# A change to a kernel

A Trainium2 kernel in raw Bass. Each change is traced through the code before it is run; then its result is given, and at the end why.

## The inputs

From the reference program:

~~~python
kernel_name = 'mk_cond_resid_d4_seqx_r8_0c6b38'
~~~

The reference program's inputs, by name, type and shape:

~~~text
x: float32 [32, 32, 256]
itok_B_0_7: int32 [32]
fside_8xS_0: float32 [8, 32]
itok_B_1_198: int32 [32]
itok_Bx257_0_4111: int32 [32, 257]
itok_B_37_3939: int32 [32]
itok_B_0_6: int32 [32]
L0_cond_weights: float32 [8, 32, 32]
L1_cond_weights: float32 [200, 32, 32]
L2_cond_Wq: float32 [256, 256]
L2_cond_Wk: float32 [128, 256]
L2_cond_Wv: float32 [128, 256]
L2_cond_Wo: float32 [256, 256]
L2_cond_q_norm_scale: float32 [32]
L2_cond_k_norm_scale: float32 [32]
L2_cond_k_blocks: float32 [4112, 4, 16, 32]
L2_cond_v_blocks: float32 [4112, 4, 16, 32]
L3_cond_W: float32 [256, 256]
L3_cond_A: float32 [8, 16, 256]
L3_cond_Bm: float32 [8, 256, 16]
L3_cond_scalings: float32 [8]
~~~

## The kernel

This version passes the check below. Parts that the changes do not touch are left out, as marked.

~~~python
import concourse.bass as bass
from concourse import mybir
from contextlib import ExitStack
import numpy as np
B, T, D = 32, 32, 256
TOK = B * T
NT = TOK // 128
BT = 128 // T
S0, S1 = 8, 200
H, G, HD = 8, 4, 32
BLK, WIN, NBLK = 16, 128, 257
NPOOL = 16 * NBLK
# ... lines 13 to 21 stand in the diff
EPS = 1e-6
BIG = float(2.0 ** 100)
MAGIC = 1.5 * 2.0 ** 23
# ... lines 25 to 33 stand in the diff
    for name, n in table:
# ... lines 35 to 39 left out
def constants():
    p = np.arange(128)
# ... lines 42 to 55 stand in the diff
    v["index"] = p[:, None]
    inv = 1.0 / np.float32(10000.0) ** (np.arange(16, dtype=np.float32) / np.float32(16))
    v["inv_freq"] = np.repeat(inv[None].astype(np.float32), 128, 0)
# ... lines 59 to 65 stand in the diff
    c = np.arange(NKEY)
# ... lines 67 to 70 left out
def build(nc, x, index_rows, fside, table, w0, w1, wqkvT_in, woT_in, norm_scales, kblocks, vblocks, w3T_in,
          aT_in, bT_in, scaling_rows, const_a, const_b, out):
    f32, bf16, i32 = mybir.dt.float32, mybir.dt.bfloat16, mybir.dt.int32
# ... lines 74 to 80 stand in the diff
    ctx = ExitStack()
    with ctx:
        def sb(name, shape, dt=f32):
            return ctx.enter_context(nc.sbuf_tensor(name, shape, dt))
        def sem(name):
            return ctx.enter_context(nc.semaphore(name))
        ca = sb("ca", [128, WA])
        cb = sb("cb", [128, WB])
        def A_(name):
            return ca[:, AT_A[name][0]:AT_A[name][1]]
        def B_(name):
            return cb[:, AT_B[name][0]:AT_B[name][1]]
        ident = B_("ident")
        vec_i = sb("vec_i", [128, 4, B], i32)
        vec = sb("vec", [128, 4, B])
        tokv = sb("tokv", [128, 4, NT])
# ... lines 97 to 109 stand in the diff
        wlive = sb("wlive", [128, 8])
        dead = sb("dead", [128, 8])
        hot = sb("hot", [S0, B])
        bias_all = sb("bias_all", [128, NT, BT])
        bias = sb("bias", [128, NT])
        tok = sb("tok", [128, 6, NT])
        pos = sb("pos", [128, 2 * NT])
        nscale = sb("nscale", [128, 2, HD])
# ... lines 118 to 124 stand in the diff
        w0_sb = sb("w0_sb", [128, 2, 32])
        subj = sb("subj", [128, 2, B])
        xs = sb("xs", [128, NT, D])
# ... lines 128 to 136 stand in the diff
        sq_a = sb("sq_a", [128, NT // 2, 384])
        ra = sb("ra", [128, 2, 12, HD])
# ... lines 139 to 153 stand in the diff
        xT = kt[:, 0:2048].rearrange("p (c t) -> p c t", c=2)
        xTo = kt[:, 2048:4096].rearrange("p (c o b i) -> p c o b i", c=2, o=BLK, b=B)
        perm = kt[:, 4096:5120].rearrange("p (n q) -> p n q", n=NT)
        sq_b = kt[:, 4096:4096 + NT // 2 * 384].rearrange("p (n q) -> p n q", n=NT // 2)
# ... lines 158 to 163 stand in the diff
        rtmp = eq[:, 0:RT * B].rearrange("p (j b) -> p j b", j=RT)
# ... lines 165 to 169 left out
        vz, kzc = kz, vraw
        NP = 4
        masks = sb("masks", [128, B, NKEY], bf16)
# ... lines 173 to 182 left out
        QT = QT_.rearrange("p (b q) -> p b q", b=B)
# ... lines 184 to 193 left out
        low = [ctx.enter_context(nc.psum_tensor(f"bank{i}", [128, 512], f32)) for i in range(3)]
        wide = ctx.enter_context(nc.psum_tensor("bank34", [128, 2, 512], f32))
        high = [ctx.enter_context(nc.psum_tensor(f"bank{i}", [128, 512], f32)) for i in range(5, 8)]
        bank = low + [wide[:, 0, :], wide[:, 1, :]] + high
# ... lines 198 to 202 left out
        s_small = sem("s_small")
# ... lines 204 to 217 stand in the diff
        v_bd = sem("v_bd")
        v_angles = sem("v_angles")
        v_mask = sem("v_mask")
        v_blk = sem("v_blk")
        v_oh = sem("v_oh")
        v_keep = sem("v_keep")
        v_x1 = sem("v_x1")
# ... lines 225 to 234 stand in the diff
        v_max = sem("v_max")
# ... lines 236 to 238 left out
        v_xam = sem("v_xam")
# ... lines 240 to 252 stand in the diff
        a_x3t = sem("a_x3t")
        a_trig = sem("a_trig")
        a_wrow = sem("a_wrow")
# ... lines 256 to 258 left out
        a_z = sem("a_z")
        a_dist = sem("a_dist")
        a_qt = sem("a_qt")
        a_t1 = sem("a_t1")
# ... lines 263 to 267 left out
        p_l1 = sem("p_l1")
        p_xt = sem("p_xt")
        p_idx = sem("p_idx")
        p_z = sem("p_z")
        p_qt = sem("p_qt")
        p_t1 = sem("p_t1")
# ... lines 274 to 278 left out
        p_x3t = sem("p_x3t")
# ... lines 280 to 285 stand in the diff
        Z_BANK = [4, 5, 6]
        QT_BANK = [0, 1]
        T1_BANK = [2, 3, 7, 4, 5, 6]
        S_BANK = [0, 1, 2]
# ... lines 290 to 292 left out
        def adapter_bank(n):
# ... lines 294 to 314 stand in the diff
            sp.dma_start(vec_i[:, :, :], index_rows.partition_broadcast(128)).then_inc(s_vec, 16)
            sp.dma_start(ca[:, :], const_a).then_inc(s_ca, 16)
# ... lines 317 to 323 left out
            sp.dma_start(nscale[:, :, :], norm_scales.partition_broadcast(128)).then_inc(s_small, 16)
            sp.dma_start(scal[:, :], scaling_rows).then_inc(s_small, 16)
# ... lines 326 to 332 stand in the diff
                sp.dma_start(out_rows[:, n, :], xs[:, n, :]).then_inc(s_out, 16)
            sp.wait_ge(s_out, 16 * NT)
        @block.gpsimd
        def _(pool):
# ... lines 337 to 375 stand in the diff
                for g in range(2):
                    pool.tensor_scalar(P[:, b % NP, g, :], P[:, b % NP, g, :], rinv[:, b, g:g + 1], 1.0,
# ... lines 378 to 385 stand in the diff
                    .then_inc(a_perm, 1)
            act.wait_ge(a_perm, NT)
# ... lines 388 to 403 stand in the diff
                                     bank[XT_BANK[n % 2]][:, 0:256].rearrange("p (c t) -> p c t", c=2),
                                     ACT.Copy).then_inc(a_xt, 1)
# ... lines 406 to 418 stand in the diff
                act.wait_ge(p_qt, n + 1)
                src = bank[QT_BANK[n % 2]][:, 0:256].rearrange("p (h b t) -> p b h t", h=2, b=BT)
                dst = QT[:, BT * n:BT * n + BT, :].rearrange("p b (h t) -> p b h t", h=2)
                nc.scalar.activation(dst, src, ACT.Copy).then_inc(a_qt, 1)
            def root(m):
# ... lines 424 to 438 stand in the diff
                    root(n // 2 - 2)
                act.wait_ge(p_z, n + 1)
                z = bank[Z_BANK[n % 3]]
                nc.scalar.activation(squares(n, 1), z[:, 0:384].unsqueeze(1), ACT.Square).then_inc(a_sq, 1)
# ... lines 443 to 467 stand in the diff
                act.wait_ge(p_t1, k + 1)
                nc.scalar.activation(t1_dst(k), t1_src(k), ACT.Copy).then_inc(a_t1, 1)
# ... lines 470 to 499 left out
        def _(dve):
            V = nc.vector
            chain = [0]
            def link(ins):
                chain[0] += 1
                ins.then_inc(v_chain, 1)
                dve.wait_ge(v_chain, chain[0])
            def blocks_of(dst, src):
                link(V.tensor_scalar(dst, src, (1.0 - BLK) / 2, 1.0 / BLK, ALU.add, ALU.mult))
                link(V.tensor_scalar(dst, dst, MAGIC, None, ALU.add))
                link(V.tensor_scalar(dst, dst, MAGIC, None, ALU.subtract))
# ... lines 511 to 514 left out
                                 A_("batch_in_tile").unsqueeze(1).unsqueeze(1).broadcast_to([128, 4, NT, BT]),
                                 ALU.mult))
            link(V.tensor_reduce(tokv[:, :, :], pick4[:, :, :, :], AX.X, ALU.add))
            link(V.tensor_scalar(idx1f[:, :], tokv[:, 1, :], 32.0, A_("channel"), ALU.mult, ALU.add))
            V.tensor_copy(idx1[:, :], idx1f[:, :]).then_inc(v_idx1, 1)
            for k in range(2):
                picked = V.tensor_scalar(subj[:, k, :], vec[:, 0, :], A_("subject")[:, k:k + 1], None, ALU.is_equal)
# ... lines 522 to 528 left out
            V.tensor_scalar(hot[:, :], vec[0:S0, 0, :], A_("index")[0:S0, :], None, ALU.is_equal).then_inc(v_hot, 1)
            link(V.tensor_tensor(rtmp[:, :, :], A_("read_batch").rearrange("p (j b) -> p j b", j=RT),
                                 vec[:, 2, :].unsqueeze(1).broadcast_to([128, RT, B]), ALU.mult))
            link(V.tensor_reduce(rkv[:, 0, :], rtmp[:, :, :], AX.X, ALU.add))
# ... lines 533 to 547 stand in the diff
                                src.unsqueeze(2).broadcast_to([128, 4, BT, 32]),
                                A_("batch_in_tile").unsqueeze(1).unsqueeze(3).broadcast_to([128, 4, BT, 32]),
                                ALU.mult).then_inc(v_bd, 1)
            def picked_weights(h):
# ... lines 552 to 575 stand in the diff
                    V.scalar_tensor_tensor(xs[:, n, :], bank[L0_BANK[g % 2]][:, 256 * (n % 2):256 * (n % 2) + 256],
                                           bias[:, n:n + 1], xs[:, n, :], ALU.add, ALU.add).then_inc(v_x1, 1)
            def add_mix1(g):
                dve.wait_ge(p_l1, g + 1)
                V.tensor_tensor(xs[:, 2 * g:2 * g + 2, :],
# ... lines 581 to 601 stand in the diff
                turned = V.tensor_scalar(turn[:, k, :, :], ang[:, :, :], float(1 / (2 * np.pi)), 0.25 * k,
                                         ALU.mult, ALU.add)
# ... lines 604 to 625 stand in the diff
            link(reduced)
            link(V.scalar_tensor_tensor(red[:, :, :, :], turn[:, :, :, :], -TWO_PI_LO, red[:, :, :, :],
                                        ALU.mult, ALU.add))
# ... lines 629 to 646 stand in the diff
                t = slice(NT * k, NT * k + NT)
                for f, (dst, sc) in enumerate(((rope_s, nsign), (rope_c, nscale))):
                    last = V.tensor_tensor(
# ... lines 650 to 654 left out
            def sum_squares(m):
# ... lines 656 to 671 stand in the diff
                if m >= 1:
                    dve.wait_ge(v_rope, 2 * m)
# ... lines 674 to 680 left out
# ... lines 681 to 691 stand in the diff
# ... lines 692 to 699 left out
                rotated.then_inc(v_rope, 1)
# ... lines 701 to 715 stand in the diff
# ... lines 716 to 720 left out
            def pick_adapter(n):
                dve.wait_ge(p_xa, n + 1)
                V.tensor_tensor(xam[:, :].rearrange("p (b t) -> p b t", b=BT),
                                adapter_bank(n)[:, 256:384].rearrange("p (b t) -> p b t", b=BT),
                                amask[:, BT * n:BT * n + BT].unsqueeze(2).broadcast_to([128, BT, T]),
                                ALU.mult).then_inc(v_xam, 1)
# ... lines 727 to 736 stand in the diff
# ... lines 737 to 756 left out
        def _(pe):
# ... lines 758 to 771 left out
            M(bank[2][:, 0:B], fside_sb[:, :, :].rearrange("s a d -> s (a d)"), hot[:, :], start=True, stop=True)\
# ... lines 773 to 785 stand in the diff
# ... lines 786 to 789 left out
                    else:
# ... lines 791 to 798 stand in the diff
                    last.then_inc(done, 1)
# ... lines 800 to 812 left out
            def queries(n):
                pe.wait_ge(v_rope, 2 * (n // 2) + 1)
                if n >= 2:
                    pe.wait_ge(a_qt, n - 1)
                for h in range(2):
                    last = X(bank[QT_BANK[n % 2]][:, 128 * h:128 * h + 128],
                             qr[:, n, 128 * h:128 * h + 128], ident)
                last.then_inc(p_qt, 1)
# ... lines 821 to 840 stand in the diff
# ... lines 841 to 843 left out
                for c in range(2):
# ... lines 845 to 874 stand in the diff
                for g in range(G):
                    last = M(bank[S_BANK[(2 * b + g // 2) % 3]][64 * (g % 2):64 * (g % 2) + 64, 0:NKEY],
                             QT[32 * g:32 * g + 32, b, :], KT[32 * g:32 * g + 32, b, :], start=True, stop=True,
                             tile_position=(32 * g, 64 * (g % 2)))
# ... lines 879 to 963 left out
        args.append(nc.dram_tensor(name, a.shape, _mybir.dt.from_np(a.dtype), kind="ExternalInput").ap())
# ... lines 965 to 988 left out
~~~

## The check

Each version is built for the chip and then run in the instruction-level simulator with its race detector on. The run must end, and the outputs must be finite and agree with the reference within bounds. A version can fail by a data race, a semaphore race, a deadlock, NaN or inf, wrong values, a read of memory that it has not written, or a refusal by the build. The simulator fills memory that was never written with NaN and refuses most reads of bytes that still belong to an earlier tile. The race detector takes semaphore waits and drains, with what follows from them, as order. Queue order serves between TensorE's matmuls and transposes, except in the row-tile case below; on another engine it does not order a compute instruction's write after an earlier compute instruction's read, whatever the distance. It also counts as data races, when nothing orders them, two engines on one PSUM bank and 32-partition quadrant, reads included; two matmuls from different row tiles of one tiling mode into one bank and quadrant; and two Pool instructions in which different Q7 cores both read or both write the same 16 partitions, the cores being counted from each operand's start partition. A wait on an engine's compute instruction covers its earlier compute instructions. Most reads of SBUF or PSUM bytes last written under another tensor's name are refused, padding included.

## Change 1, to the kernel above

~~~diff
--- before.py
+++ after.py
@@ -13,9 +13,9 @@
 NSLOT = (WIN - 1 + T + BLK - 2) // BLK + 1
 NKEY = NSLOT * BLK
 HK = NKEY // 2
-BR = 128 // NSLOT
-RT = (B + BR - 1) // BR
-RP = [min(BR, B - j * BR) * NSLOT for j in range(RT)]
+RT = 3
+RP = [112, 112, 128]
+RO = [0, 112, 224]
 NR = B * NSLOT
 NA, RANK = 8, 16
 SCALE = 256.0 ** -0.5
@@ -25,9 +25,9 @@
 TWO_PI_HI = 6.28125
 TWO_PI_LO = float(2 * np.pi - 6.28125)
 PI_SAFE = 3.1415925
-COLS_A = [("batch_in_tile", BT), ("channel", 1), ("read_batch", RT * B), ("slot", RT), ("read_row", RT),
-          ("write_batch", B), ("half", 1), ("write_row", 1), ("offset", 8), ("code", 1), ("adapter", 1),
-          ("index", 1), ("inv_freq", 16), ("half_sign", 32), ("subject", 2), ("same_channel", 32), ("other_parity", 2)]
+COLS_A = [("batch_in_tile", BT), ("channel", 1), ("read_batch", RT * B), ("slot", RT),
+          ("write_batch", B), ("half", 1), ("offset", 8), ("code", 1), ("adapter", 1),
+          ("index", 1), ("inv_freq", 16), ("half_sign", 32), ("subject", 2), ("same_channel", 32)]
 COLS_B = [("ident", 128), ("iota", 128), ("later", 128), ("distance", NKEY)]
 def columns(table):
     at, out = 0, {}
@@ -42,14 +42,13 @@
     v = {}
     v["batch_in_tile"] = (p[:, None] // T == np.arange(BT)[None]).astype(np.float32)
     v["channel"] = (p % 32)[:, None]
-    rb = np.arange(RT)[None] * BR + p[:, None] // NSLOT
+    row = np.array(RO)[None] + p[:, None]
+    rb = row // NSLOT
     v["read_batch"] = (rb[:, :, None] == np.arange(B)[None, None]).reshape(128, -1)
-    v["slot"] = np.repeat((p % NSLOT)[:, None], RT, 1)
-    v["read_row"] = rb * NBLK
+    v["slot"] = row % NSLOT
     wb = (p % 64) // 2
     v["write_batch"] = wb[:, None] == np.arange(B)[None]
     v["half"] = (p % 2)[:, None]
-    v["write_row"] = (wb * NBLK)[:, None]
     v["offset"] = 2 * np.arange(8)[None] + (p // 64)[:, None]
     v["code"] = ((p // T) * 2 + (p % T) // 16)[:, None]
     v["adapter"] = (p // RANK)[:, None]
@@ -59,7 +58,6 @@
     v["half_sign"] = np.repeat(np.where(np.arange(32) < 16, 1.0, -1.0)[None], 128, 0)
     v["subject"] = p[:, None] // 32 + 4 * np.arange(2)[None]
     v["same_channel"] = (p[:, None] % 32) == np.arange(32)[None]
-    v["other_parity"] = np.where((p // 64)[:, None] == np.arange(2)[None], 0.0, -100000.0)
     v["ident"] = p[:, None] == p[None]
     v["iota"] = np.repeat(p[None], 128, 0)
     v["later"] = (p[None] > p[:, None]) & (p[None] // 64 == p[:, None] // 64)
@@ -74,7 +72,6 @@
     ALU, ACT, AX = mybir.AluOpType, mybir.ActivationFunctionType, mybir.AxisListType
     x_rows = x.rearrange("(n b) t d -> (b t) n d", b=BT)
     out_rows = out.rearrange("(n b) t d -> (b t) n d", b=BT)
-    table_rows = table.rearrange("b (n o) -> (b n) o", o=1)
     w1_rows = w1.rearrange("s c d -> (s c) d")
     k_rows = kblocks.rearrange("n g o d -> n (g o d)")
     v_rows = vblocks.rearrange("n g o d -> n (g o d)")
@@ -97,13 +94,10 @@
         idx1f = sb("idx1f", [128, NT])
         idx1 = sb("idx1", [128, NT], i32)
         rkv = sb("rkv", [128, 4, RT])
-        ridx = sb("ridx", [128, RT], i32)
         rblk_i = sb("rblk_i", [128, RT], i32)
         rblk = sb("rblk", [128, RT])
         wtmp = sb("wtmp", [128, B])
         wkv = sb("wkv", [128, 8])
-        widx = sb("widx", [128, 2], i32)
-        wtab_i = sb("wtab_i", [128, 2], i32)
         wtab = sb("wtab", [128, 4])
         wrap = sb("wrap", [128, 8])
         wblk = sb("wblk", [128, 8])
@@ -118,7 +112,10 @@
         nsign = sb("nsign", [128, 2, HD])
         rope_c = sb("rope_c", [128, 2 * NT, HD])
         rope_s = sb("rope_s", [128, 2 * NT, HD])
-        mid = sb("mid", [128, 4, B])
+        mid = sb("mid", [128, 4, NT])
+        wg = sb("wg", [128, NT, 32])
+        trig = sb("trig", [128, 2, 2 * NT, 16])
+        kept = sb("kept", [128, NR])
         fside_sb = sb("fside_sb", [S0, BT, HD])
         scal = sb("scal", [128, 1])
         amask = sb("amask", [128, B])
@@ -128,9 +125,6 @@
         kz = sb("kz", [128, RT, BLK * 128])
         early = kz[:, :, :].rearrange("p j n -> p (j n)")
         bd = early[:, 0:2048].rearrange("p (m n q) -> p m n q", m=2, n=NT)
-        wg = early[:, 2048:2304].rearrange("p (n d) -> p n d", n=NT)
-        trig = early[:, 2304:2816].rearrange("p (k n i) -> p k n i", k=2, n=2 * NT)
-        kept = early[0:BLK, 2816:2816 + NR]
         wqkvT = sb("wqkvT", [128, 2, 512])
         w3T = sb("w3T", [128, 2, D])
         abT = sb("abT", [128, 512])
@@ -139,15 +133,13 @@
         rb = sb("rb", [128, 2, 12, HD])
         ss = sb("ss", [128, 3, NT, 12])
         eps = sb("eps", [128, 1])
-        strip = sb("strip", [128, 2 * BLK - 1], bf16)
-        wlive16 = sb("wlive16", [128, BLK])
+        strip = sb("strip", [128, 34])
         qr = sb("qr", [128, NT, D])
         new = sb("new", [128, 8, 2, 128])
         kraw = sb("kraw", [128, RT, BLK * 128])
         vraw = sb("vraw", [128, RT, BLK * 128])
         keep = sb("keep", [128, RT, BLK])
-        parts = sb("parts", [128, 3, NT, 2, 128], bf16)
-        OH = sb("OH", [128, BLK, NR], bf16)
+        OH = sb("OH", [128, NT, NR])
         KT = sb("KT", [128, B, NKEY])
         VT = sb("VT", [128, B, NKEY])
         kt = KT[:, :, :].rearrange("p b c -> p (b c)")
@@ -158,6 +150,10 @@
         def squares(n, count):
             return (sq_a, sq_b)[n // (NT // 2)][:, n % (NT // 2):n % (NT // 2) + count, :]
         vflat = VT[:, :, :].rearrange("p b c -> p (b c)")
+        seen = kt[:, 0:4 * NBLK].bitcast(i32).rearrange("p (j n) -> p j n", j=4)
+        iota = kt[:, 4 * NBLK:5 * NBLK]
+        found = kt[:, 5 * NBLK:6 * NBLK]
+        tile_masks = vflat[:, 0:NT * NKEY // 2].bitcast(bf16).rearrange("p (n c) -> p n c", n=NT)
         wrow = vflat[:, 1024:2048]
         eq = vflat[:, 2048:3072]
         rrow = vflat[:, 3456:3456 + NR]
@@ -204,14 +200,15 @@
         s_wqkv = sem("s_wqkv")
         s_w3 = sem("s_w3")
         s_g1 = sem("s_g1")
-        s_rt = sem("s_rt")
-        s_wt = sem("s_wt")
-        s_k = sem("s_k")
-        s_v = sem("s_v")
+        s_tab = sem("s_tab")
+        s_mask = sem("s_mask")
+        s_k = [sem(f"s_k{j}") for j in range(RT)]
+        s_v = [sem(f"s_v{j}") for j in range(RT)]
         s_out = sem("s_out")
         v_idx1 = sem("v_idx1")
         v_pick0 = sem("v_pick0")
-        v_idxt = sem("v_idxt")
+        v_rblk = sem("v_rblk")
+        g_iota = sem("g_iota")
         v_hot = sem("v_hot")
         v_column = sem("v_column")
         a_perm = sem("a_perm")
@@ -225,10 +222,6 @@
         v_x2 = sem("v_x2")
         v_zread = sem("v_zread")
         v_sums = sem("v_sums")
-        a_first = [sem("a_first_k"), sem("a_first_v")]
-        v_rest = [sem("v_rest_k"), sem("v_rest_v")]
-        a_second = [sem("a_second_k"), sem("a_second_v")]
-        v_third = [sem("v_third_k"), sem("v_third_v")]
         v_mid = sem("v_mid")
         g_mask = sem("g_mask")
         v_rope = sem("v_rope")
@@ -240,13 +233,11 @@
         v_fin = sem("v_fin")
         v_chain = sem("v_chain")
         g_ones = sem("g_ones")
-        v_live = sem("v_live")
-        a_oh = sem("a_oh")
         p_hit = sem("p_hit")
         p_keep = sem("p_keep")
         v_kept = sem("v_kept")
         s_wo = sem("s_wo")
-        g_zk = sem("g_zk")
+        v_zk = sem("v_zk")
         g_zv = sem("g_zv")
         g_norm = sem("g_norm")
         a_ot = sem("a_ot")
@@ -280,6 +271,7 @@
         p_xa = sem("p_xa")
         p_h = sem("p_h")
         PICK_BANK = [0, 1]
+        WROW_BANK, RROW_BANK = [5, 6], 7
         L0_BANK = [3, 4]
         L1_BANK = [5, 6]
         XT_BANK = [7, 2]
@@ -294,21 +286,18 @@
             return bank[TAIL_BANK if n < NT - 1 else S_BANK[0]]
         NT1 = 2 * BLK
         KEEP_AT = 2
-        HITS = {0: range(0, 8), 1: range(8, 16)}
-        def whole(m, kind):
-            return new[:, 2 * m:2 * m + 2, kind, :]
-        def part(i, m, kind):
-            return parts[:, i, 2 * m:2 * m + 2, kind, :]
         def t1_dst(k):
             return (VT if k < BLK else KT)[:, :, NSLOT * (k % BLK):NSLOT * (k % BLK) + NSLOT]
         def t1_src(k):
             return bank[T1_BANK[k % 6]][:, 0:NR].rearrange("p (b s) -> p b s", b=B)
-        OH_DVE = 14
         def clear_args(dst, raw, j):
             r = RP[j]
             return (dst[0:r, j, :].rearrange("p (o g d) -> p g o d", g=G, o=BLK),
                     raw[0:r, j, :].rearrange("p (g o d) -> p g o d", g=G, o=BLK),
                     keep[0:r, j, :].unsqueeze(1).unsqueeze(3).broadcast_to([r, G, BLK, HD]))
+        def seen_rows(eng, j, p, b, slots):
+            eng.dma_start(seen[p:p + len(b) * slots, j, :],
+                          table[b.start:b.stop, :].unsqueeze(1).broadcast_to([len(b), slots, NBLK])).then_inc(s_tab, 16)
         block = ctx.enter_context(nc.Block())
         @block.sync
         def _(sp):
@@ -326,7 +315,12 @@
             sp.dma_start(w3T[:, :, :], w3T_in).then_inc(s_w3, 16)
             sp.dma_start(abT[:, 0:256].rearrange("p (c n) -> p c n", c=2), aT_in).then_inc(s_w3, 16)
             sp.dma_start(abT[:, 256:512], bT_in).then_inc(s_w3, 16)
-            sp.wait_ge(g_zk, RT)
+            sp.wait_ge(g_mask, 2)
+            for b in range(BT):
+                for r in range(BT):
+                    sp.dma_start(masks[32 * r:32 * r + 32, :, :].rearrange("p (n b) c -> p n b c", b=BT)[:, :, b, :],
+                                 tile_masks[32 * b:32 * b + 32, :, :]).then_inc(s_mask, 16)
+            sp.wait_ge(v_zk, RT)
             sp.dma_start(woT[:, :, :], woT_in).then_inc(s_wo, 16)
             for n in range(NT):
                 sp.wait_ge(v_fin, n + 1)
@@ -337,39 +331,32 @@
             pool.memset(eps[:, :], HD * EPS).then_inc(g_ones, 1)
             pool.memset(strip[:, :], 0.0).then_inc(g_ones, 1)
             pool.wait_ge(g_ones, 2)
-            pool.memset(strip[:, BLK - 1:BLK], 1.0).then_inc(g_ones, 1)
+            pool.memset(strip[0:64, 2:3], 1.0).then_inc(g_ones, 1)
+            pool.memset(strip[64:128, 3:4], 1.0).then_inc(g_ones, 1)
+            pool.wait_ge(g_ones, 4)
+            pool.iota(iota, [[1, NBLK]], base=0, channel_multiplier=0, allow_small_or_imprecise_dtypes=True)\
+                .then_inc(g_iota, 1)
             def gather(dst, src, idx, done):
                 pool.indirect_dma_start(out=dst, out_offset=None, in_=src,
                                         in_offset=bass.IndirectOffsetOnAxis(ap=idx, axis=0)).then_inc(done, 16)
             pool.wait_ge(v_idx1, 1)
             for n in range(NT):
                 gather(wg[:, n, :], w1_rows, idx1[:, n:n + 1], s_g1)
-            pool.wait_ge(v_idxt, 1)
+            pool.wait_ge(v_rblk, 1)
+            for raw, rows, landed in ((vraw, v_rows, s_v), (kraw, k_rows, s_k)):
+                for j in range(RT):
+                    gather(raw[0:RP[j], j, :], rows, rblk_i[0:RP[j], j:j + 1], landed[j])
+            pool.wait_ge(a_dist, NT)
+            for h in range(2):
+                half_tiles = tile_masks[:, 4 * h:4 * h + 4, :]
+                pool.tensor_scalar(half_tiles, half_tiles, (WIN / 2) ** 2, BIG, ALU.is_gt, ALU.mult).then_inc(g_mask, 1)
+            pool.wait_ge(v_keep, RT)
+            pool.wait_ge(p_l1, 4)
             for j in range(RT):
-                gather(rblk_i[0:RP[j], j:j + 1], table_rows, ridx[0:RP[j], j:j + 1], s_rt)
-            for j in range(2):
-                gather(wtab_i[:, j:j + 1], table_rows, widx[:, j:j + 1], s_wt)
-            pool.wait_ge(s_rt, 16 * RT)
-            for j in range(RT):
-                gather(kraw[0:RP[j], j, :], k_rows, rblk_i[0:RP[j], j:j + 1], s_k)
-            for j in range(RT):
-                gather(vraw[0:RP[j], j, :], v_rows, rblk_i[0:RP[j], j:j + 1], s_v)
-            def mask(b):
-                pool.wait_ge(a_dist, b + 1)
-                pool.tensor_scalar(masks[:, b, :], masks[:, b, :], (WIN / 2) ** 2, BIG, ALU.is_gt, ALU.mult)\
-                    .then_inc(g_mask, 1)
-            for b in range(B // 2):
-                mask(b)
-            pool.wait_ge(v_keep, 1)
-            pool.wait_ge(v_zread, 1)
-            for raw, dst, landed, done in ((vraw, vz, s_v, g_zv), (kraw, kzc, s_k, g_zk)):
-                pool.wait_ge(landed, 16 * RT)
-                if dst is kzc:
-                    pool.wait_ge(g_zv, RT)
-                for j in range(RT):
-                    pool.tensor_tensor(*clear_args(dst, raw, j), ALU.mult).then_inc(done, 1)
-            for b in range(B // 2, B):
-                mask(b)
+                pool.wait_ge(s_v[j], 16)
+                dst, raw, flags = clear_args(vz, vraw, j)
+                for g in range(G):
+                    pool.tensor_tensor(dst[:, g, :, :], raw[:, g, :, :], flags[:, g, :, :], ALU.mult).then_inc(g_zv, 1)
             pool.wait_ge(p_t1, BLK)
             for b in range(B):
                 pool.wait_ge(v_rinv, b + 1)
@@ -378,8 +365,22 @@
                                        ALU.mult, ALU.mult).then_inc(g_norm, 1)
         @block.scalar
         def _(act):
+            seen_rows(act, 0, 0, range(0, 10), NSLOT)
+            seen_rows(act, 0, 110, range(10, 11), 2)
+            seen_rows(act, 1, 0, range(10, 11), 9)
+            seen_rows(act, 1, 9, range(11, 20), NSLOT)
+            seen_rows(act, 1, 108, range(20, 21), 4)
+            seen_rows(act, 2, 0, range(20, 21), 7)
+            seen_rows(act, 2, 7, range(21, 32), NSLOT)
+            for h in range(2):
+                seen_rows(act, 3, 64 * h, range(0, B), 2)
             act.wait_ge(s_ca, 16)
             act.wait_ge(s_cb, 16)
+            act.wait_ge(p_idx, 1)
+            for h in range(2):
+                nc.scalar.activation(wrow[:, 512 * h:512 * h + 512], bank[WROW_BANK[h]][:, :], ACT.Copy)\
+                    .then_inc(a_wrow, 1)
+            nc.scalar.activation(rrow, bank[RROW_BANK][:, 0:NR], ACT.Copy).then_inc(a_wrow, 1)
             act.wait_ge(v_column, 1)
             for n in range(NT):
                 nc.scalar.activation(perm[:, n, :], B_("iota"), ACT.Square, bias=tok[:, 2, n:n + 1], scale=-1.0)\
@@ -388,16 +389,10 @@
             for n in range(0, NT, 4):
                 nc.scalar.activation(perm[:, n:n + 4, :], perm[:, n:n + 4, :], ACT.Relu, bias=1.0, scale=-1.0)\
                     .then_inc(a_perm, 4)
-            def distances(b):
-                nc.scalar.activation(masks[:, b, :], B_("distance"), ACT.Square, bias=mid[:, 3, b:b + 1])\
+            act.wait_ge(v_mid, 1)
+            for n in range(NT):
+                nc.scalar.activation(tile_masks[:, n, :], B_("distance"), ACT.Square, bias=mid[:, 3, n:n + 1])\
                     .then_inc(a_dist, 1)
-            act.wait_ge(v_mid, 1)
-            for b in range(B // 2):
-                distances(b)
-            act.wait_ge(p_idx, 1)
-            for h in range(2):
-                nc.scalar.activation(wrow[:, 512 * h:512 * h + 512], bank[h][:, :], ACT.Copy).then_inc(a_wrow, 1)
-            nc.scalar.activation(rrow, bank[3][:, 0:NR], ACT.Copy).then_inc(a_wrow, 1)
             for n in range(NT):
                 act.wait_ge(p_xt, n + 1)
                 nc.scalar.activation(xT[:, :, 128 * n:128 * n + 128],
@@ -406,13 +401,6 @@
                 nc.scalar.activation(xTo[:, :, :, BT * n:BT * n + BT, :].rearrange("p c o b i -> p c o (b i)"),
                                      bank[XT_BANK[n % 2]][:, 256:512].rearrange("p (c o e) -> p c o e", c=2, o=BLK),
                                      ACT.Copy).then_inc(a_xt, 1)
-            act.wait_ge(v_live, 1)
-            for o in range(OH_DVE, BLK):
-                nc.scalar.activation(OH[:, o, :], rrow, ACT.Square, bias=wlive16[:, o:o + 1], scale=-1.0)\
-                    .then_inc(a_oh, 1)
-            for o in range(OH_DVE, BLK):
-                act.wait_ge(a_oh, o - OH_DVE + 1)
-                nc.scalar.activation(OH[:, o, :], OH[:, o, :], ACT.Relu, bias=1.0, scale=-1.0).then_inc(a_oh, 1)
             act.wait_ge(v_angles, 1)
             nc.scalar.activation(trig[:, :, :, :], red[:, :, :, :], ACT.Sin).then_inc(a_trig, 1)
             def queries_out(n):
@@ -424,15 +412,6 @@
                 act.wait_ge(v_sums, m + 1)
                 nc.scalar.activation(ss[:, 1, 2 * m:2 * m + 2, :], ss[:, 0, 2 * m:2 * m + 2, :], ACT.Sqrt,
                                      bias=eps[:, 0:1]).then_inc(a_root, 1)
-            def first_part(m, kind):
-                if kind == 0:
-                    act.wait_ge(v_rope, 2 * m + 2)
-                else:
-                    act.wait_ge(a_z, 4 * m + 4)
-                nc.scalar.activation(part(0, m, kind), whole(m, kind), ACT.Copy).then_inc(a_first[kind], 1)
-            def second_part(m, kind):
-                act.wait_ge(v_rest[kind], m + 1)
-                nc.scalar.activation(part(1, m, kind), whole(m, kind), ACT.Copy).then_inc(a_second[kind], 1)
             act.wait_ge(g_ones, 2)
             for n in range(NT):
                 if n >= 4 and n % 2 == 0:
@@ -443,25 +422,12 @@
                 nc.scalar.activation(qr[:, n, :], z[:, 0:256], ACT.Copy).then_inc(a_z, 1)
                 nc.scalar.activation(new[:, n, :, :], z[:, 256:512].rearrange("p (k q) -> p k q", k=2), ACT.Copy)\
                     .then_inc(a_z, 1)
-                if n % 2 == 1:
-                    first_part(n // 2, 1)
-                    if n >= 3:
-                        second_part(n // 2 - 1, 1)
             root(NT // 2 - 2)
-            for b in range(B // 2, B):
-                distances(b)
-            FIRST_AT, SECOND_AT = (1, 9, 16, 24), (6, 13, 20, 26)
             for k in range(NT1):
-                if k == 8:
+                if k == 10:
                     root(NT // 2 - 1)
-                if k == 5:
-                    second_part(NT // 2 - 1, 1)
-                if k in FIRST_AT:
-                    first_part(FIRST_AT.index(k), 0)
-                if k in SECOND_AT:
-                    second_part(SECOND_AT.index(k), 0)
                 if k == BLK:
-                    act.wait_ge(g_zk, RT)
+                    act.wait_ge(v_zk, RT)
                     act.wait_ge(v_sums, NT // 2)
                 if k >= BLK and k % 2 == 0:
                     queries_out((k - BLK) // 2)
@@ -533,15 +499,30 @@
             link(V.tensor_scalar(rkv[:, 1, :], rkv[:, 0, :], float(1 - WIN), 0.0, ALU.add, ALU.max))
             blocks_of(rkv[:, 2, :], rkv[:, 1, :])
             link(V.tensor_tensor(rkv[:, 0, :], rkv[:, 2, :], A_("slot"), ALU.add))
-            V.tensor_tensor(ridx[:, :], rkv[:, 0, :], A_("read_row"), ALU.add)
             link(V.tensor_tensor(wtmp[:, :], A_("write_batch"), vec[:, 2, :], ALU.mult))
             link(V.tensor_reduce(wkv[:, 0:1], wtmp[:, :], AX.X, ALU.add))
             blocks_of(wkv[:, 2:3], wkv[:, 0:1])
             link(V.scalar_tensor_tensor(wkv[:, 1:2], wkv[:, 2:3], float(-BLK), wkv[:, 0:1], ALU.mult, ALU.add))
             link(V.tensor_tensor(wkv[:, 3:4], wkv[:, 2:3], A_("half"), ALU.add))
-            link(V.tensor_tensor(wkv[:, 4:5], wkv[:, 3:4], A_("write_row"), ALU.add))
-            V.tensor_copy(widx[:, 0:1], wkv[:, 4:5])
-            V.tensor_scalar(widx[:, 1:2], wkv[:, 4:5], 1.0, None, ALU.add).then_inc(v_idxt, 1)
+            link(V.tensor_scalar(wkv[:, 4:5], wkv[:, 3:4], 1.0, None, ALU.add))
+            def look_up(j, rows, index, block):
+                return V.scalar_tensor_tensor(found[0:rows, :], iota[0:rows, :], index, seen[0:rows, j, :],
+                                              ALU.is_equal, ALU.mult, accum_out=block)
+            dve.wait_ge(g_iota, 1)
+            dve.wait_ge(s_tab, 16 * 9)
+            for j in range(RT):
+                link(look_up(j, RP[j], rkv[0:RP[j], 0, j:j + 1], rblk[0:RP[j], j:j + 1]))
+            V.tensor_copy(rblk_i[0:RP[0], 0:2], rblk[0:RP[0], 0:2])
+            V.tensor_copy(rblk_i[0:RP[2], 2:3], rblk[0:RP[2], 2:3]).then_inc(v_rblk, 1)
+            for k in range(2):
+                link(look_up(3, 128, wkv[:, 3 + k:4 + k], wtab[:, k:k + 1]))
+            V.tensor_scalar(wrap[:, :], A_("offset"), wkv[:, 1:2], None, ALU.is_lt)
+            link(V.tensor_tensor(wtab[:, 2:3], wtab[:, 1:2], wtab[:, 0:1], ALU.subtract))
+            V.tensor_scalar(wblk[:, :], wrap[:, :], wtab[:, 2:3], wtab[:, 0:1], ALU.mult, ALU.add).then_inc(v_blk, 1)
+            link(V.tensor_scalar(tok[:, 0, :], tokv[:, 2, :], A_("channel"), None, ALU.add))
+            blocks_of(tok[:, 2, :], tok[:, 0, :])
+            link(V.scalar_tensor_tensor(tok[:, 1, :], tok[:, 2, :], float(-BLK), tok[:, 0, :], ALU.mult, ALU.add))
+            V.tensor_scalar(tok[:, 2, :], tok[:, 1, :], 8.0, A_("code"), ALU.mult, ALU.add).then_inc(v_column, 1)
             def block_diagonal(m, h, src):
                 n = slice(4 * h, 4 * h + 4)
                 V.tensor_tensor(bd[:, m, n, :].rearrange("p n (b d) -> p n b d", b=BT),
@@ -552,24 +533,15 @@
                 dve.wait_ge(p_pick, h + 1)
                 block_diagonal(0, h, bank[PICK_BANK[h]][:, 0:128].rearrange("p (n d) -> p n d", n=4))
             picked_weights(0)
-            link(V.tensor_scalar(tok[:, 0, :], tokv[:, 2, :], A_("channel"), None, ALU.add))
-            blocks_of(tok[:, 2, :], tok[:, 0, :])
-            link(V.scalar_tensor_tensor(tok[:, 1, :], tok[:, 2, :], float(-BLK), tok[:, 0, :], ALU.mult, ALU.add))
-            V.tensor_scalar(tok[:, 2, :], tok[:, 1, :], 8.0, A_("code"), ALU.mult, ALU.add).then_inc(v_column, 1)
             picked_weights(1)
-            link(V.tensor_scalar(mid[:, 0, :], vec[:, 2, :], float(1 - WIN), 0.0, ALU.add, ALU.max))
+            link(V.tensor_scalar(mid[:, 0, :], tokv[:, 2, :], float(1 - WIN), 0.0, ALU.add, ALU.max))
             blocks_of(mid[:, 1, :], mid[:, 0, :])
-            link(V.scalar_tensor_tensor(mid[:, 2, :], mid[:, 1, :], float(BLK), vec[:, 2, :], ALU.mult, ALU.subtract))
+            link(V.scalar_tensor_tensor(mid[:, 2, :], mid[:, 1, :], float(BLK), tokv[:, 2, :], ALU.mult, ALU.subtract))
             V.tensor_scalar(mid[:, 3, :], mid[:, 2, :], WIN / 2 - 0.5, None, ALU.add).then_inc(v_mid, 1)
             dve.wait_ge(p_bias, 1)
             link(V.tensor_tensor(bias_all[:, :, :], bank[2][:, 0:B].rearrange("p (n b) -> p n b", b=BT),
                                  A_("batch_in_tile").unsqueeze(1).broadcast_to([128, NT, BT]), ALU.mult))
             link(V.tensor_reduce(bias[:, :], bias_all[:, :, :], AX.X, ALU.add))
-            V.tensor_scalar(wrap[:, :], A_("offset"), wkv[:, 1:2], None, ALU.is_lt)
-            V.tensor_copy(pos[:, 0:NT], tok[:, 0, :])
-            link(V.tensor_scalar(wkv[:, 5:6], wkv[:, 3:4], float(BLK), None, ALU.mult))
-            link(V.scalar_tensor_tensor(pos[:, NT:2 * NT], wrap[:, :], float(BLK), A_("offset"), ALU.mult, ALU.add))
-            link(V.tensor_scalar(pos[:, NT:2 * NT], pos[:, NT:2 * NT], wkv[:, 5:6], None, ALU.add))
             def add_mix0(g):
                 dve.wait_ge(p_l0, g + 1)
                 for n in (2 * g, 2 * g + 1):
@@ -581,21 +553,32 @@
                                 bank[L1_BANK[g % 2]][:, :].rearrange("p (n d) -> p n d", n=2),
                                 xs[:, 2 * g:2 * g + 2, :], ALU.add).then_inc(v_x2, 1)
             add_mix0(0)
+            add_mix0(1)
             dve.wait_ge(s_g1, 16 * NT)
             block_diagonal(1, 0, wg[:, 0:4, :])
-            add_mix0(1)
             block_diagonal(1, 1, wg[:, 4:8, :])
             add_mix0(2)
             add_mix0(3)
-            dve.wait_ge(s_wt, 32)
-            dve.wait_ge(s_rt, 16 * RT)
-            link(V.tensor_copy(wtab[:, 0:2], wtab_i[:, :]))
-            V.tensor_copy(rblk[0:RP[0], 0:2], rblk_i[0:RP[0], 0:2])
-            link(V.tensor_tensor(wtab[:, 2:3], wtab[:, 1:2], wtab[:, 0:1], ALU.subtract))
-            V.tensor_copy(rblk[0:RP[2], 2:3], rblk_i[0:RP[2], 2:3]).then_inc(v_blk, 1)
-            V.tensor_scalar(wblk[:, :], wrap[:, :], wtab[:, 2:3], wtab[:, 0:1], ALU.mult, ALU.add).then_inc(v_blk, 1)
-            add_mix1(0)
+            dve.wait_ge(a_wrow, 3)
+            eq3 = eq.rearrange("p (j q) -> p j q", j=8)
+            for j in range(8):
+                struck = V.scalar_tensor_tensor(eq3[:, j, :], wrow[:, 128 * j:128 * j + 128], wblk[:, j:j + 1],
+                                                B_("later"), ALU.is_equal, ALU.mult, accum_out=dead[:, j:j + 1])
+                if j == 3:
+                    add_mix1(0)
+            link(struck)
             add_mix1(1)
+            link(V.scalar_tensor_tensor(wlive[:, :], dead[:, :], -10000.0, wblk[:, :], ALU.mult, ALU.add))
+            for j in range(NT):
+                if j == 3:
+                    add_mix1(2)
+                if j == 6:
+                    add_mix1(3)
+                V.tensor_scalar(OH[:, j, :], rrow, wlive[:, j:j + 1], None, ALU.is_equal).then_inc(v_oh, 1)
+            V.tensor_copy(pos[:, 0:NT], tok[:, 0, :])
+            link(V.tensor_scalar(wkv[:, 5:6], wkv[:, 3:4], float(BLK), None, ALU.mult))
+            link(V.scalar_tensor_tensor(pos[:, NT:2 * NT], wrap[:, :], float(BLK), A_("offset"), ALU.mult, ALU.add))
+            link(V.tensor_scalar(pos[:, NT:2 * NT], pos[:, NT:2 * NT], wkv[:, 5:6], None, ALU.add))
             link(V.tensor_tensor(ang[:, :, :], pos[:, :].unsqueeze(2).broadcast_to([128, 2 * NT, 16]),
                                  A_("inv_freq").unsqueeze(1).broadcast_to([128, 2 * NT, 16]), ALU.mult))
             for k in range(2):
@@ -604,22 +587,6 @@
             link(turned)
             link(V.tensor_scalar(turn[:, :, :, :], turn[:, :, :, :], MAGIC, None, ALU.add))
             link(V.tensor_scalar(turn[:, :, :, :], turn[:, :, :, :], MAGIC, None, ALU.subtract))
-            dve.wait_ge(a_wrow, 3)
-            eq3 = eq.rearrange("p (j q) -> p j q", j=8)
-            for j in range(8):
-                struck = V.scalar_tensor_tensor(eq3[:, j, :], wrow[:, 128 * j:128 * j + 128], wblk[:, j:j + 1],
-                                                B_("later"), ALU.is_equal, ALU.mult, accum_out=dead[:, j:j + 1])
-            link(struck)
-            add_mix1(2)
-            link(V.scalar_tensor_tensor(wlive[:, :], dead[:, :], -10000.0, wblk[:, :], ALU.mult, ALU.add))
-            V.tensor_tensor(wlive16[:, :].rearrange("p (j k) -> p j k", k=2),
-                            wlive[:, :].unsqueeze(2).broadcast_to([128, 8, 2]),
-                            A_("other_parity").unsqueeze(1).broadcast_to([128, 8, 2]), ALU.add).then_inc(v_live, 1)
-            dve.wait_ge(v_live, 1)
-            for o in range(OH_DVE):
-                if o == 2:
-                    add_mix1(3)
-                V.tensor_scalar(OH[:, o, :], rrow, wlive16[:, o:o + 1], None, ALU.is_equal).then_inc(v_oh, 1)
             for k in range(2):
                 reduced = V.scalar_tensor_tensor(red[:, k, :, :], turn[:, k, :, :], -TWO_PI_HI, ang[:, :, :],
                                                  ALU.mult, ALU.add)
@@ -629,18 +596,19 @@
             link(V.tensor_scalar(red[:, 1, :, :], red[:, 1, :, :], float(np.pi / 2), None, ALU.add))
             V.tensor_scalar(red[:, :, :, :], red[:, :, :, :], PI_SAFE, -PI_SAFE, ALU.min, ALU.max)\
                 .then_inc(v_angles, 1)
-            dve.wait_ge(p_hit, BLK)
-            V.tensor_scalar(kept, bank[0][0:BLK, 0:NR], -1.0, 1.0, ALU.mult, ALU.add).then_inc(v_kept, 1)
-            dve.wait_ge(p_keep, 1)
-            V.tensor_copy(keep[0:RP[0], 0:2, :], bank[1][0:RP[0], 0:2 * BLK].rearrange("p (j o) -> p j o", j=2))
-            V.tensor_copy(keep[0:RP[2], 2, :], bank[1][0:RP[2], 2 * BLK:3 * BLK]).then_inc(v_keep, 1)
-            dve.wait_ge(v_keep, 1)
+            dve.wait_ge(p_hit, 1)
+            V.tensor_scalar(kept[:, :], bank[0][:, 0:NR], -1.0, 1.0, ALU.mult, ALU.add).then_inc(v_kept, 1)
             dve.wait_ge(s_small, 32)
-            dve.wait_ge(a_trig, 1)
             for k, factor in enumerate((-SCALE, 1.0)):
                 scaled = V.tensor_scalar(nscale[:, k, :], nscale[:, k, :], 1.0, factor * float(HD) ** 0.5,
                                          ALU.add, ALU.mult)
             link(scaled)
+            dve.wait_ge(p_keep, 1)
+            for j in range(RT):
+                V.tensor_copy(keep[0:RP[j], j, :].rearrange("p (k q r) -> p q k r", k=2, q=4),
+                              bank[1][0:RP[j], 128 * j:128 * j + 128]
+                              .rearrange("p (q k r) -> p q k r", q=4, k=16)[:, :, 0:2, :]).then_inc(v_keep, 1)
+            dve.wait_ge(a_trig, 1)
             link(V.tensor_tensor(nsign[:, :, :], nscale[:, :, :],
                                  A_("half_sign").unsqueeze(1).broadcast_to([128, 2, HD]), ALU.mult))
             for k in range(2):
@@ -656,16 +624,12 @@
                 dve.wait_ge(a_sq, 2 * m + 2)
                 V.tensor_reduce(ss[:, 0, 2 * m:2 * m + 2, :], squares(2 * m, 2).rearrange("p n (h d) -> p n h d", h=12),
                                 AX.X, ALU.add).then_inc(v_sums, 1)
-            def rest(m, kind):
-                dve.wait_ge(a_first[kind], m + 1)
-                V.tensor_tensor(whole(m, kind), whole(m, kind), part(0, m, kind), ALU.subtract)\
-                    .then_inc(v_rest[kind], 1)
-            def third_part(m, kind):
-                dve.wait_ge(a_second[kind], m + 1)
-                V.tensor_tensor(part(2, m, kind), whole(m, kind), part(1, m, kind), ALU.subtract)\
-                    .then_inc(v_third[kind], 1)
+            def clear_keys(j):
+                dve.wait_ge(s_k[j], 16)
+                dve.wait_ge(v_keep, RT)
+                dve.wait_ge(g_zv, G * RT)
+                V.tensor_tensor(*clear_args(kzc, kraw, j), ALU.mult).then_inc(v_zk, 1)
             sum_squares(0)
-            rest(0, 1)
             for m in range(NT // 2):
                 t, u = slice(2 * m, 2 * m + 2), slice(NT + 2 * m, NT + 2 * m + 2)
                 dve.wait_ge(a_z, 4 * m + 4)
@@ -681,11 +645,6 @@
                 rotated.then_inc(v_zread, 1)
                 if m < NT // 2 - 1:
                     sum_squares(m + 1)
-                if m < 2:
-                    rest((1, 3)[m], 1)
-                    third_part((0, 2)[m], 1)
-                if m >= 1:
-                    rest(m - 1, 0)
                 dve.wait_ge(v_zread, m + 1)
                 half_turn = "p n h (k i) -> p (n h) k i"
                 V.tensor_tensor(ra[:, :, :, :].rearrange(half_turn, k=2), ra[:, :, :, :].rearrange(half_turn, k=2),
@@ -701,15 +660,11 @@
                 V.tensor_tensor(new[:, t, 0, :].rearrange("p n (h d) -> p n h d", h=G), ra[:, :, H:12, :],
                                 ss[:, 2, t, H:12].unsqueeze(3).broadcast_to([128, 2, G, HD]), ALU.mult)\
                     .then_inc(v_rope, 1)
-                if m == 0:
-                    rest(2, 1)
-                    third_part(1, 1)
                 if m == 1:
-                    third_part(3, 1)
-                if m >= 1:
-                    third_part(m - 1, 0)
-            rest(NT // 2 - 1, 0)
-            third_part(NT // 2 - 1, 0)
+                    clear_keys(0)
+                if m == 2:
+                    clear_keys(1)
+                    clear_keys(2)
             V.tensor_scalar(amask[:, :], vec[:, 3, :], A_("adapter"), scal[:, 0:1], ALU.is_equal, ALU.mult)\
                 .then_inc(v_mask, 1)
             def normalise(b):
@@ -727,10 +682,10 @@
             def add_last(n):
                 dve.wait_ge(p_h, n + 1)
                 V.tensor_tensor(xs[:, n, :], tail_bank(n)[:, 0:256], xs[:, n, :], ALU.add).then_inc(v_fin, 1)
+            dve.wait_ge(s_mask, 16 * BT * BT)
             for i in range(B + 8):
                 if i < B:
                     dve.wait_ge(p_s, i + 1)
-                    dve.wait_ge(g_mask, i + 1)
                     if i >= NP:
                         dve.wait_ge(p_pt, i - NP + 1)
                     for g in range(2):
@@ -773,13 +728,14 @@
                 .then_inc(p_bias, 1)
             def spread_block_numbers():
                 pe.wait_ge(s_cb, 16)
-                pe.wait_ge(v_blk, 2)
+                pe.wait_ge(v_blk, 1)
                 for j in range(8):
-                    X(bank[j // 4][:, 128 * (j % 4):128 * (j % 4) + 128], wblk[:, j:j + 1].broadcast_to([128, 128]), ident)
+                    X(bank[WROW_BANK[j // 4]][:, 128 * (j % 4):128 * (j % 4) + 128], wblk[:, j:j + 1].broadcast_to([128, 128]), ident)
                 for j in range(RT):
-                    last = X(bank[3][:, BR * NSLOT * j:BR * NSLOT * j + RP[j]],
+                    last = X(bank[RROW_BANK][:, RO[j]:RO[j] + RP[j]],
                              rblk[0:RP[j], j:j + 1].broadcast_to([RP[j], 128]), ident[0:RP[j], 0:RP[j]])
                 last.then_inc(p_idx, 1)
+            spread_block_numbers()
             for m, (banks, done, added) in enumerate(((L0_BANK, p_l0, v_x1), (L1_BANK, p_l1, v_x2))):
                 for g in range(4):
                     pe.wait_ge(v_bd, 2 * m + g // 2 + 1)
@@ -791,8 +747,8 @@
                         pe.wait_ge(v_x1, 2 * (g + 1))
                         if g >= 2:
                             pe.wait_ge(v_x2, g - 1)
-                        if g == 2:
-                            spread_block_numbers()
+                        if g == 0:
+                            pe.wait_ge(a_wrow, 3)
                     for n in (2 * g, 2 * g + 1):
                         last = M(bank[banks[g % 2]][:, 256 * (n % 2):256 * (n % 2) + 256], bd[:, m, n, :],
                                  xs[:, n, :], start=True, stop=True)
@@ -821,20 +777,18 @@
             pe.wait_ge(s_wqkv, 16)
             pe.wait_ge(a_xt, 2 * NT)
             for n in range(NT):
-                if n in HITS:
-                    pe.wait_ge(g_ones, 3)
-                    for o in HITS[n]:
-                        if o < OH_DVE:
-                            pe.wait_ge(v_oh, o + 1)
-                        else:
-                            pe.wait_ge(a_oh, BLK - OH_DVE + o - OH_DVE + 1)
-                        M(bank[0][0:BLK, 0:NR], strip[:, BLK - 1 - o:2 * BLK - 1 - o], OH[:, o, :],
-                          start=(o == 0), stop=(o == BLK - 1), skip_group_check=True).then_inc(p_hit, 1)
+                if n == 0:
+                    pe.wait_ge(g_ones, 4)
+                    for j in range(NT):
+                        pe.wait_ge(v_oh, j + 1)
+                        q = slice(32 * (j % 4), 32 * (j % 4) + 32)
+                        last = M(bank[0][q, 0:NR], strip[:, 2 - 2 * (j // 4):34 - 2 * (j // 4)], OH[:, j, :],
+                                 start=(j < 4), stop=(j >= 4), tile_position=(0, 32 * (j % 4)), skip_group_check=True)
+                    last.then_inc(p_hit, 1)
                 if n == KEEP_AT:
                     pe.wait_ge(v_kept, 1)
                     for j in range(RT):
-                        last = X(bank[1][0:RP[j], BLK * j:BLK * j + BLK],
-                                 kept[:, BR * NSLOT * j:BR * NSLOT * j + RP[j]], ident[0:BLK, 0:BLK])
+                        last = X(bank[1][0:RP[j], 128 * j:128 * j + 128], kept[:, RO[j]:RO[j] + RP[j]], ident)
                     last.then_inc(p_keep, 1)
                 if n >= 3:
                     pe.wait_ge(a_z, 2 * (n - 2))
@@ -845,30 +799,30 @@
                     last = M(z[:, 256:512], xTo[:, c, 2 * n:2 * n + 2, :, :].rearrange("p o b i -> p (o b i)"),
                              wqkvT[:, c, 256:512], start=(c == 0), stop=(c == 1))
                 last.then_inc(p_z, 1)
-            for k in range(NT1):
+            for k in range(0, NT1, 4):
                 kind, o = k // BLK, k % BLK
                 clean = (vz, kzc)[kind]
-                z = bank[T1_BANK[k % 6]]
-                if k == 3:
+                z = [bank[T1_BANK[(k + i) % 6]] for i in range(4)]
+                if k == 0:
+                    pe.wait_ge(g_zv, G * RT)
                     pe.wait_ge(a_z, 2 * NT)
-                if kind == 1 and o % 2 == 0:
+                if kind == 1:
                     queries(o // 2)
-                if k == 0:
-                    pe.wait_ge(g_zv, RT)
+                    queries(o // 2 + 1)
                 if k == BLK:
-                    pe.wait_ge(g_zk, RT)
-                if k >= 6:
-                    pe.wait_ge(a_t1, k - 5)
-                for j in range(RT):
-                    M(z[:, BR * NSLOT * j:BR * NSLOT * j + RP[j]],
-                      clean[0:RP[j], j, 128 * o:128 * o + 128], ident[0:RP[j], 0:RP[j]],
-                      start=(j == 0), stop=False, is_transpose=True, skip_group_check=True)
-                if o % 4 == 0:
-                    pe.wait_ge(v_third[1 - kind], o // 4 + 1)
-                for i in range(3):
-                    last = M(z[:, 0:NR], parts[:, i, o // 2, 1 - kind, :], OH[:, o, :], start=False, stop=(i == 2),
-                             skip_group_check=True)
-                last.then_inc(p_t1, 1)
+                    pe.wait_ge(v_zk, RT)
+                if k >= 4:
+                    pe.wait_ge(a_t1, k - 2)
+                for i in range(4):
+                    for j in range(RT):
+                        M(z[i][:, RO[j]:RO[j] + RP[j]], clean[0:RP[j], j, 128 * (o + i):128 * (o + i) + 128],
+                          ident[0:RP[j], 0:RP[j]], start=(j == 0), stop=False, is_transpose=True, skip_group_check=True)
+                if kind == 1:
+                    pe.wait_ge(v_rope, 2 * (o // 4) + 2)
+                for i in range(4):
+                    writers = slice(64 * (i % 2), 64 * (i % 2) + 64)
+                    M(z[i][:, 0:NR], new[writers, (o + i) // 2, 1 - kind, :], OH[writers, (o + i) // 2, :], start=False,
+                      stop=True, tile_position=(64 * (i % 2), 0), skip_group_check=True).then_inc(p_t1, 1)
             def scores(b):
                 if b >= 1:
                     pe.wait_ge(v_max, 2 * b - 1)
~~~

### Trace

1. Inventory, in diff order.
- Constants: `RP = [112, 112, 128]`, `RO = [0, 112, 224]`. Columns `read_row`, `write_row`, `other_parity` go, and `slot` follows `row`.
- Tensors: `ridx`, `widx`, `wtab_i`, `wlive16`, `parts` go. `wg`, `trig`, `kept` become tensors. `strip` is fp32 of 34 columns, and `OH` is fp32 `[128, NT, NR]`. `seen`, `iota`, `found` alias KT, and `tile_masks` aliases VT.
- Semaphores: `s_tab`, `s_mask`, lists `s_k`/`s_v`, `v_rblk`, `g_iota`, `v_zk`. The table-gather and three-part-split ones go.
- SP: 16 mask copies. Pool: strip, iota, gathers, two mask operations, 12 value clears. ACT: nine table loads, earlier `wrow`, eight distances.
- DVE: table look-up, one-hot rows, keep copies, key clears, `s_mask` wait. PE: spread into banks 5, 6, 7, tiled hits, T1 in groups of four.

2. Row counts. `NSLOT = 173//16+1 = 11`, NKEY = 176, NR = 352. RP sums to 352, and RO gives 0:112, 112:224, 224:352. Table loads: j=0 has 110 rows plus 2 of batch 10. j=1 has its other 9, then 99, then 4 of batch 20. j=2 has 7 and 121. The j=3 pair fills 64+64 rows. Each tile is full; nine loads give 144, matching `dve.wait_ge(s_tab, 16 * 9)`.

3. Space. OH stays 11264 bytes per partition. `parts` frees 12288, while `wg` (1024), `trig` (2048) and `kept` (1408) add 4480. The total shrinks.

4. KT aliases. `seen` covers floats 0:1028, `iota` 1028:1285, `found` 1285:1542. Could `xT = kt[:, 0:2048]` overwrite them early? The x transposes follow the second mix, whose `v_x2` comes from DVE after the linked look-ups. The layer matmuls also follow `spread_block_numbers()`, which waits `v_blk`. Each look-up is linked, so reuse of `found` is ordered, and perm begins at 4096. All bytes carry the KT name.

5. Spread banks. `wrow` sources are banks 5 and 6, `rrow` uses 7. L1 matmuls reuse 5 and 6 after `pe.wait_ge(a_wrow, 3)`; XT use of bank 7 follows that on the same PE queue. DVE produces `v_blk` before `picked_weights`, and its inputs need only table loads, iota and earlier vectors. No cycle appears.

6. Mixes. DVE performs add_mix0(0) and (1), then second diagonals, then (2) and (3). PE m=0,g=2 needs `v_bd` 2 and earlier additions, both supplied. For m=1, g=2 needs `v_x2` 1, from add_mix1(0) after j=3. Live.

7. Hits. For j=0, `strip[:, 2:34]` has its ones at output columns 0 (upper half) and 1 (lower half). For j=4, `0:32` puts them at 2 and 3. The output row is 32q+2k+r with j=4k+q, for offset 8k+2q+r. The keep copy reads `(q k r)` and writes `(k q r)`, so values agree. The start flags for j=0..3 clear separate quadrants; j=4..7 accumulate there. The Trainium skill's PSUM page makes the zero region bank by written quadrant, so these groups do not erase each other. All row tiles are full height.

8. Clears. `vz = kz` overwrites `bd`. Pool waits `p_l1` 4, covering the last matmul that reads it. DVE writes `kzc = vraw` after `g_zv` 12, which covers Pool's reads. PE waits 12 for values and `v_zk` 3 for keys. Pool's `v_keep` 3 comes from DVE before rotations, so clear_keys closes no cycle.

9. T1 banks. k=0 uses positions 0..3; k=4 uses 4,5,0,1 and waits `a_t1` 2. k=8 uses 2..5 and waits 6. k=28 uses 4,5,0,1 and waits 26. Each bank's last reader is covered. Odd positions always receive row tile 64 and even positions row tile 0, so parity stops the two row tiles from meeting in a bank. The transposes are full-array, fp32, and set the bits that the final matmul adds on. At k=20 queries(3) needs `a_qt` 2, delivered by ACT at k=18, whose p_t1 was already issued.

10. VT aliases. `tile_masks = vflat[:, 0:NT * NKEY // 2]` covers floats 0:704. `wrow`, `eq`, `rrow` start at 1024 or later, so they are disjoint from it. Writers: ACT distances, then Pool in place after `a_dist` 8. Readers: SP after `sp.wait_ge(g_mask, 2)`, 16 DMAs, each `.then_inc(s_mask, 16)`. Mask rows 32b:32b+32 of tile n carry batch 4n+b, as the copies assume.

11. Who writes VT next? ACT, at k=0: `t1_dst(0)` is `VT[:, :, 0:11]`, that is floats 176b to 176b+10. For b=0..3 these start at 0, 176, 352, 528, all inside `tile_masks`, on all partitions. What orders that write after the DMA reads? ACT waits `p_t1` 1. That follows PE's waits for `g_zv` 12 and `a_z` 16. `g_zv` follows Pool's `g_mask` issue, `v_keep`, `p_l1` and `s_v`. Pool never waits `s_mask`.

12. Could another path carry it? `s_mask` is new and its only wait is DVE's `dve.wait_ge(s_mask, 16 * BT * BT)`, after the rotations and `amask`. DVE increments that ACT takes before k=0 (`v_sums` up to 3, `v_angles`, `v_mid`, `v_column`) precede it. `root(NT // 2 - 1)` at k=10 and `v_zk` at k=16 precede it too. SP itself moves on to `v_zk` without waiting for its copies. A semaphore that reaches `g_mask` 2 proves only that the masks were computed, before the reads began. The skill's DMA page says the ordering available is the full completion semaphore; issue order supplies none. So the mask copies' source reads and ACT's first VT copy are unordered on every schedule, though in time the copies may finish long before.

13. Could the PE's later waits or `s_wo` help? `s_wo` belongs to another DMA, issued after `v_zk`; it comes after k=0..15 have written VT. The question stays open in the code.

14. Remaining places. Softmax reads of `masks` follow the `s_mask` wait. The broadcast table source has three dims against a two-dim destination of equal count; the Trainium skill does not say how the builder treats that, and no verdict rests on it.

15. Weighing. Arithmetic, banks, space and liveness hold. The one fault met is the write-after-read on VT floats 0:704 between SP's DMAs and ACT's T1 copy at k=0, absent a wait on `s_mask`. A detector that orders by semaphores should report it as a data race before outputs are compared.

Verdict before the run: it fails with a data race (chance of passing: 10 in 100).

### Result

The version failed with a data race.

~~~text
RaceCondition: Single-core race (core 0)
WRITE(VT) without proper synchronization with prior op READ(VT) that updates s_mask to 64, but this WRITE only waited on s_mask >= 0. The prior op is SDMA packets on HWDGE queue of SP (qSPDynamicHW) engines 0,1,2,3,4,5,6,7,8,9,10,11,12,13,14,15 (#16 on engine 0).
Prior Instruction I-69 :  SP DMACopy out=[dt.bfloat16@masks_set+540672:[[5632, 32], [704, 8], [1, 176]]] in=[dt.bfloat16@VT_set:[[11264, 32], [176, 8], [1, 176]]] queue=qSPDynamicHW mode=Copy oob_is_err=True cce_op=AluOpType.bypass single_packet=False ant_dge_precooked=False  update:S[s_mask]+=16
Current Instruction I-375 : ACT Activation wait:S[p_t1]>=1 out=[dt.float32@VT_set:[[5632, 128], [176, 32], [1, 11]]] in=[dt.float32@bank2_set:[[512, 128], [1, 352]], 0, 1, 0] func=ActivationFunctionType.Copy  update:S[a_t1]++1
~~~

## Trying a fix

Steps 11 and 12 found this. I-69 is the fourth mask copy (`b=0`, `r=3`), hence `s_mask` 64; I-375 is ACT's k=0 write, waiting only `p_t1` 1. ACT's k=0 write must come after all 16 copies, 256, since each of them reads floats that it writes.

~~~diff
--- before.py
+++ after.py
@@ -424,4 +424,5 @@
                     .then_inc(a_z, 1)
             root(NT // 2 - 2)
+            act.wait_ge(s_mask, 16 * BT * BT)
             for k in range(NT1):
                 if k == 10:
~~~

`BT` is 4, so the wait asks for 256, the full count of the 16 copies, and every read of `tile_masks` ends before ACT writes VT. It closes no cycle: SP needs `g_mask` 2, which needs only `a_dist` 8 and Pool's gathers, all ahead of the T1 loop. No space is added. What remains is a later fault that this race hid, in the T1 row tiles, the key clears or the mask layout. Chance of passing: 82 in 100.

The patched version passed the check.

The run confirms that the `s_mask` wait closes the race and that nothing behind it fails this check; the patched version was not run on a chip. The patch cures the fault: ACT's first write over the staged masks now follows all 16 copies. The words "before ACT writes VT" above hold for the T1 copies only: ACT fills `wrow` and `rrow` earlier, on VT floats outside `tile_masks`. By the same reasoning the same wait on PE, under `if k == 0:` before the T1 transposes, would also serve, through `p_t1`; that form was not run.

## Why change 1 failed

The deciding rule, from the DMA page cited in step 12, is that the full completion semaphore shows that a DMA has finished; `g_mask` only lets the copies start. In the kernel before the change, distances were written straight into `masks`, so VT held no staged copy.

A late copy on a chip would read T1 data as mask values. The hazard is real but depends on timing; not run.

The trace in hindsight. The verdict before the run was right. Step 11 decided it, with 10 for the aliased floats and 12 for the missing wait.

Step 13 is false where it says the `s_wo` copy "comes after k=0..15 have written VT". That DMA waits for `sp.wait_ge(v_zk, RT)`, and `clear_keys` needs `s_k`, `v_keep` and `g_zv`, no `a_t1`. Nothing orders it after those writes. Its conclusion stands, since the only wait for `s_wo` is PE's, after the T1 loop.

Step 14's doubt about the broadcast table source is settled: the build accepted it, and the patched version keeps it.

To carry over. When an engine overwrites bytes that a DMA reads, as with a staging buffer laid over a tensor that is written later, check that the engine's chain of waits includes the full count of the DMA's completion semaphore, not only the semaphore that let the DMA start.
